# Two chained multi-head cross-attention layers with a second set of context tokens

A Trainium2 kernel in raw Bass, and a series of changes to it. Each change is traced through the code, then its result is given.

Each layer runs one software-pipelined loop over steps `t` on all engines; `due` and `due_group` decide at which step a batch or a group of four heads does each piece of work. In the second layer the tensor engine forms scores for the row maximum (`NAT`), shifted scores (`TR`), a product of the rounded exponentials `PH` with a Gram matrix (`GP`), and the group outputs in `PV`. The scalar engine writes the exponentials into the eight slots of `P` and their rounded copies into the four slots of `PH`; the vector engine forms `PM` and `ZP`, and gpsimd adds the two halves of `ZP` into the ring `ZS`, whose column sums `E21` places in row 21 of each head. In the second layer `Ring` deals out two shared PSUM banks in order and returns the event that frees the bank's earlier holder. Counting semaphores order all of it: an increment rides on the producing instruction, and the consumer waits for a number computed from batch, group or head.

## The inputs

The reference program's inputs, by name, type and shape:

~~~text
x: float32 [16, 256, 320]
ctx_2048: float32 [16, 256, 512]
fside_S_0: float32 [256]
L0_xattn_Wq: float32 [320, 320]
L0_xattn_Wk: float32 [512, 320]
L0_xattn_Wv: float32 [512, 320]
L0_xattn_Wk_ip: float32 [512, 320]
L0_xattn_Wv_ip: float32 [512, 320]
L0_xattn_Wout: float32 [320, 320]
L0_xattn_bout: float32 [320]
L1_xattn_W_q: float32 [320, 320]
L1_xattn_W_k: float32 [512, 320]
L1_xattn_W_v: float32 [512, 320]
L1_xattn_W_k_ip: float32 [512, 320]
L1_xattn_W_v_ip: float32 [512, 320]
L1_xattn_W_out: float32 [320, 320]
L1_xattn_b_out: float32 [320]
~~~

## The kernel

This version passes the check below. Parts that the changes do not touch are left out, as marked.

~~~python
from contextlib import ExitStack
import concourse.bass as bass
from concourse import mybir
F32 = mybir.dt.float32
F32R = mybir.dt.float32r
BF16 = mybir.dt.bfloat16
ALU = mybir.AluOpType
ACT = mybir.ActivationFunctionType
AX = mybir.AxisListType
B, S, C, CD, H, D = 16, 256, 320, 512, 20, 16
T = 256
HG = 4
NGRP = H // HG
SLOT = 32
CK, CC = 112, (0, 112, 208)
TWICE = 3 * CK - C
MT = [(0, 112), (112, 112), (224, 96)]
OF_GROUP = ((0,), (0, 1), (1,), (1, 2), (2,))
KC = CD // 128
Q_PARTS = (0, 1, 0)
K_PARTS = (0, 0, 1)
KQ, KM = 65, 65
STACKS = 2 * len(Q_PARTS)
LEAD = 11
SCALE = float(D) ** -0.5
EPS = 1e-12
NP = 8
T0, T1 = -2 * H, B * H + 3 * H
def due(t, off):
    b, r = divmod(t - off, H)
    return b + 1 if r == 0 and 0 <= b + 1 < B else None
def due_group(t, off):
    g, r = divmod(t - off, HG)
    return g if r == 0 and 0 <= g < B * NGRP else None
class Ring:
    def __init__(self, banks):
        self.banks, self.freed, self.bank = banks, [], {}
    def take(self, key, freed):
        n = len(self.freed)
        self.freed.append(freed)
        self.bank[key] = self.banks[n % len(self.banks)]
        return self.bank[key], self.freed[n - len(self.banks)] if n >= len(self.banks) else None
def product(e, out, pairs):
    for n, (lhs, rhs) in enumerate(pairs):
        ins = e.matmul(out, lhs, rhs, start=(n == 0), stop=(n == len(pairs) - 1))
    return ins
def product3(e, out, lhs, rhs, cut_l, cut_r, chunks):
    return product(e, out, [(cut_l(lhs[i], c), cut_r(rhs[j], c)) for c in range(chunks) for i, j in ((0, 0), (1, 0), (0, 1))])
def semaphores(nc, ctx, tag, names):
    return {n: ctx.enter_context(nc.semaphore(tag + n)) for n in names.split()}
def whole(w_dr):
    return w_dr.rearrange("(k p) n -> p k n", p=128)
def stage(flat, n0, k):
    return flat[:, n0:n0 + k * C].rearrange("p (k n) -> p k n", n=C)
def layer0(nc, ctx, a, parts_h, x1, x1_t):
    NT, NI, NG, NV = 77, T - 77, 2, D + 1
    TRK = KM + 2 * NG
    AT = dict(q=(-9, -5, -1), k=(-8, -4, 0), spill=(-7, -3, 1), x_in=-22, xts=-14, c_in=-15, cts=-1, tl=2, norm=3, g0=3, tpt=4,
              sem=6, v=(10, 14, 18), xb_in=50, num=44, xb=54, hst=48, htl=49, om=(64, 67), y=(65, 68), yt=(70, 71), out=69, out_t=73)
    def sb(name, shape, dt=F32):
        return ctx.enter_context(nc.sbuf_tensor(name + "_0", shape, dt))
    def pair(name, shape):
        return sb(name + "H", shape, F32R), sb(name + "L", shape, F32R)
    def bank(name):
        return ctx.enter_context(nc.psum_tensor(name + "_0", [128, 512], F32))
    WQ, WO = pair("WQ", [128, 3, C]), pair("WO", [128, 3, C])
    WK, WKI = sb("WK", [128, KC, C]), sb("WKI", [128, KC, C])
    WV, WVI = pair("WV", [128, KC, C]), pair("WVI", [128, KC, C])
    BIAS, IDENT, MASK = sb("BIAS", [128, C]), sb("IDENT", [128, 128]), sb("MASK", [128, 2])
    XT, XTS = sb("XT", [128, 3, S]), pair("XTS", [128, 3, S])
    CT, CTS = sb("CT", [128, KC, T]), pair("CTS", [128, KC, T])
    QKF, PARTS = sb("QKF", [128, 3, 2 * S]), sb("PARTS", [128, 3, 2, 2 * S], F32R)
    QS, KS, SEL = sb("QS", [TRK, H, S], F32R), sb("KS", [TRK, H, T], F32R), sb("SEL", [2 * NG, T])
    MX, NH = sb("MX", [128, 2, 2, 8]), sb("NH", [8, 2, 2, S], F32R)
    P, TA, PVS = sb("P", [128, NP, 2 * S]), sb("TA", [128, 2, 2 * S]), sb("PVS", [128, 2 * S])
    ON = sb("ON", [128, 2, 2, 2, H * NV])
    HS, HT, Y, YT, XB = sb("HS", [128, 2, C]), pair("HT", [128, 3, S]), sb("Y", [128, 2, C]), sb("YT", [128, 3, S]), sb("XB", [128, 2, C])
    R1 = sb("R1", [128, 2, 2, H])
    VA, VB = sb("VA", [NT, 2, H, SLOT]), sb("VB", [128, 2, 2, H, SLOT])
    IPONE, G0 = sb("IPONE", [128, H]), sb("G0", [NT, T])
    TPM, TP, TPT = sb("TPM", [128, 4, 2]), sb("TP", [128, 2, NT]), sb("TPT", [NT, S])
    SN, ST, TMP = sb("SN", [128, 2, 2, NI]), sb("ST", [128, 2, 2 * S]), sb("TMP", [128, 2, 2, NI])
    NAT = [bank(f"NAT{k}") for k in range(2)]
    TR = [bank(f"TR{k}") for k in range(2)]
    PV = bank("PV")
# ... lines 86 to 93 left out
    FILLS = 6
# ... lines 95 to 522 left out
        def load_x(b):
            for c, c0 in enumerate(CC):
                e.dma_start(XT[0:CK, c, :], a["x_t"][b, c0:c0 + CK, :]).then_inc(q["x_in"], 16)
        def load_ctx(b):
            e.dma_start(CT[:, :, :], a["ctx_t"][b].rearrange("(k q) t -> q k t", q=128)).then_inc(q["c_in"], 16)
        def spill(b, m):
            m0, mn = MT[m]
            e.wait_ge(q["qk_lo"], 3 * b + m + 1)
            for i in range(2):
                e.dma_start(parts_h[b % 2, i, :, m0:m0 + mn, :].rearrange("j r t -> r j t"),
                            PARTS[0:mn, m, :, i * S:(i + 1) * S].bitcast(F32)).then_inc(q[f"spilled{m}"], 16)
        def stack(b, hg):
            h0, h1 = HG * hg, HG * hg + HG
            for r in range(len(Q_PARTS)):
                for i, dst, parts, n in ((0, QS, Q_PARTS, S), (1, KS, K_PARTS, T)):
                    e.dma_start(dst[16 * r:16 * r + 16, h0:h1, 0:n].bitcast(F32),
                                parts_h[b % 2, i, parts[r], D * h0:D * h1, 0:n].rearrange("(h d) t -> d h t", d=D)).then_inc(q[f"stack{hg}"], 16)
# ... lines 540 to 608 left out
        e.wait_ge(q["store"], 16 * B)
        e.wait_ge(q["store_t"], 48 * B)
        for hg in range(NGRP):
            e.wait_ge(q[f"stack{hg}"], 16 * STACKS * B)
def layer1(nc, ctx, a, parts_h, vall, x1, x1_t, out):
    NT, NI, NV = T - 4, 4, D + 6
    N2 = NT - 128
    TRK = KM + 2
    AT = dict(q=(-3, 1, 5), k=(-2, 2, 6), spill=(-1, 3, 7), x_in=-22, xts=-12, c_in=-18, cts=-6, gr=(4, 8), v=(10, 12), kbd=12, scm=14,
              vip_in=20, vip=32, cmb=46, root=(46, 47, 48, 49), sem=(52, 53, 54), fu=55, tx=(56, 57, 58), ptt=59, ipm=61, hst=64, om=(69, 73), out=75,
              xb_in=59, xb=63)
    ONCE = -12
    NS, NZ, NIP = 4, 6, B * NI
    def sb(name, shape, dt=F32):
        return ctx.enter_context(nc.sbuf_tensor(name + "_1", shape, dt))
    def pair(name, shape):
        return sb(name + "H", shape, F32R), sb(name + "L", shape, F32R)
    def bank(name):
        return ctx.enter_context(nc.psum_tensor(name + "_1", [128, 512], F32))
    WQ, WO = pair("WQ", [128, 3, C]), pair("WO", [128, 3, C])
    WK, WV = pair("WK", [128, KC, C]), pair("WV", [128, KC, C])
    BIAS, IDENT, MASK = sb("BIAS", [128, C]), sb("IDENT", [128, 128]), sb("MASK", [128, 2])
    XT, XTS = sb("XT", [128, 3, S]), pair("XTS", [128, 3, S])
    CT, CTS = sb("CT", [128, KC, T]), pair("CTS", [128, KC, T])
    QKF, PARTS = sb("QKF", [128, 3, 2 * S]), sb("PARTS", [128, 3, 2, 2 * S], F32R)
    QS, KS = sb("QS", [TRK, H, S], F32R), sb("KS", [TRK, H, T], F32R)
    MX, NH = sb("MX", [128, 2, 2, 8]), sb("NH", [4, 2, 2, S], F32R)
    P, PVS = sb("P", [128, NP, 2 * S]), sb("PVS", [128, S])
    PH, PM = sb("PH", [128, NS, 2 * S], F32R), sb("PM", [128, 2, 2 * S])
    ZP, ZS = sb("ZP", [128, 2, 2 * S]), sb("ZS", [128, NZ, S])
    GH, GL = sb("GH", [128, 2, 3, 128], F32R), sb("GL", [128, 2, 3, 128], F32R)
    E21, ONES, HALF = sb("E21", [128, SLOT]), sb("ONES", [128, 128]), sb("HALF", [128, NIP])
    ON = sb("ON", [128, 2, 2, H * NV])
    HS, HT, XB = sb("HS", [128, 2, C]), pair("HT", [128, 3, S]), sb("XB", [128, 2, C])
    RZ = sb("RZ", [128, 2, H])
    VB = sb("VB", [128, 2, 2, H, SLOT])
    KIP, RN = sb("KIP", [128, 3, NIP]), sb("RN", [128, 2, NIP])
    KMASK, KBD = sb("KMASK", [128, 8, 4]), sb("KBD", [128, 3, 8, 4])
    VMASK, VIP, SC = sb("VMASK", [80, C]), sb("VIP", [80, 2, C]), sb("SC", [128, 2, 2, 80])
    NRM, FU, FM, PT = sb("NRM", [128, 4, 2, H]), sb("FU", [128, 5, 2, 80]), sb("FM", [128, 4, 2, H]), sb("PT", [80, S])
    NAT = [bank(f"NAT{k}") for k in range(2)]
    TR = [bank(f"TR{k}") for k in range(2)]
    PV, GP = bank("PV"), bank("GP")
    ring = Ring([bank(f"MISC{k}") for k in range(2)])
    q = semaphores(nc, ctx, "s1_", "w_q w_k w_v w_rest w_sel sel x_in c_in xn_in spilled0 spilled1 spilled2 stack0 stack1 stack2 stack3 "
                   "stack4 mrow0 mrow1 store fill clear clear_q w_hi w_lo xt_hi xt_lo ct_hi ct_lo qk qk_f qk_hi qk_lo gr vc gh gl w_ip once once_s once_q rn "
                   "vall_out vip_in kbd scm sc vip vm v nat mx mxt nh nm tr exp ph pm gp zp zs pv pvs ont on cmb nrm fu fexp tx "
                   "ptt pt ipm hs hst ht_hi ht_lo om y xb")
    flat = P[:, :, :].rearrange("p r n -> p (r n)")
    q_raw, k_raw, v_raw = stage(flat, 0, 3), stage(flat, 3 * C, KC), stage(flat, (3 + KC) * C, KC)
    o_raw = stage(PM[:, :, :].rearrange("p r n -> p (r n)"), 0, 3)
    ki_raw = stage(ON[:, :, :, :].rearrange("p b a n -> p (b a n)"), 0, KC)
    vi_raw = stage(ZS[:, :, :].rearrange("p r n -> p (r n)"), 0, KC)
    once = XB[:, :, :].rearrange("p a n -> p (a n)")
    CIP, SQ = (once[:, n * KC * NIP:(n + 1) * KC * NIP].rearrange("p (k n) -> p k n", n=NIP) for n in range(2))
    VALL = HS[0:NIP, 0, :]
    rows = PV[0:4, S:2 * S]
    SEL = VIP[0:2, 0, 0:T]
    FILLS = 10
    block = ctx.enter_context(nc.Block())
    def heads_of(b):
        return ON[:, b % 2, :, :].rearrange("p a (h s) -> p a h s", s=NV)
    @block.tensor
    def _(e):
        for t in range(T0, T1):
            s = t + LEAD
            if 0 <= s < B * H:
                b, h = divmod(s, H)
                if s == 0:
                    e.wait_ge(q["w_rest"], 8 * 16)
                    e.wait_ge(q["sel"], 16)
                    e.wait_ge(q["fill"], FILLS)
                if h % HG == 0:
                    e.wait_ge(q[f"stack{h // HG}"], 16 * STACKS * (b + 1))
                if s >= 2:
                    e.wait_ge(q["mx"], s - 1)
                for i in range(2):
                    ins = e.matmul(NAT[s % 2][:, i * T:(i + 1) * T], QS[0:KQ, h, i * 128:(i + 1) * 128],
                                   KS[0:KQ, h, :], start=True, stop=True)
                ins.then_inc(q["nat"], 1)
            g = due_group(t, HG - LEAD + 1)
            if g is not None:
                if g:
                    e.wait_ge(q["nm"], g)
                if g >= 4:
                    e.wait_ge(q["pvs"], g - 3)
                e.wait_ge(q["mx"], HG * g + HG)
                for i in range(2):
                    ins = e.transpose(rows[:, i * 128:(i + 1) * 128], MX[:, g % 2, i, 0:4], IDENT[:, :])
                ins.then_inc(q["mxt"], 1)
            s = t
            if 0 <= s < B * H:
# ... lines 701 to 703 left out
                if s >= 2:
                    e.wait_ge(q["exp"], s - 1)
                for i in range(2):
                    ins = e.matmul(TR[s % 2][:, i * S:(i + 1) * S], KS[0:TRK, h, i * 128:(i + 1) * 128],
                                   QS[0:TRK, h, :], start=True, stop=True)
                ins.then_inc(q["tr"], 1)
            s = t - 2
            if 0 <= s < B * H:
                b, h = divmod(s, H)
                p, k = b % 2, s % NS
                if h == 0:
                    e.wait_ge(q["gl"], 3 * (b + 1))
                e.wait_ge(q["ph"], s + 1)
                if s:
                    e.wait_ge(q["zp"], s)
                p0, p1 = PH[:, k, 0:S], PH[0:N2, k, S:2 * S]
                product(e, GP[:, 0:S], [(GH[:, p, 0, :], p0), (GL[:, p, 0, :], p0)])
                product(e, GP[:, S:2 * S], [(GH[:, p, 1, :], p0), (GL[:, p, 1, :], p0), (GH[0:N2, p, 2, :], p1),
                                            (GL[0:N2, p, 2, :], p1)]).then_inc(q["gp"], 1)
            g = due_group(t, HG + 3)
            if g is not None:
                b, hg = divmod(g, NGRP)
                heads = [(j, HG * hg + j, (HG * g + j) % NP) for j in range(HG)]
                if hg == 0:
                    e.wait_ge(q["v"], 2 * (b + 1))
                    e.wait_ge(q["vc"], 2 * (b + 1))
                e.wait_ge(q["exp"], HG * g + HG)
                if g:
                    e.wait_ge(q["pvs"], g)
                e.wait_ge(q["nm"], min(g + 4, B * NGRP))
                e.wait_ge(q["zs"], HG * g + HG)
                for i in range(2):
                    for j, h, r in heads:
                        e.matmul(PV[SLOT * j:SLOT * (j + 1), 0:S], VB[:, b % 2, i, h, :], P[:, r, i * S:(i + 1) * S],
                                 start=i == 0, stop=False)
                for j, h, r in heads:
                    ins = e.matmul(PV[SLOT * j:SLOT * (j + 1), 0:S], E21[:, :], ZS[:, (HG * g + j) % NZ, :], start=False, stop=True)
                ins.then_inc(q["pv"], 1)
            for m, off in enumerate(AT["k"]):
                b = due(t, off)
                if b is not None:
                    (m0, mn), k = MT[m], ring.bank["qk", b, m]
                    if m == 0:
                        if b == 0:
                            e.wait_ge(q["w_lo"], 2)
                        e.wait_ge(q["ct_lo"], b + 1)
                    product3(e, k[0:mn, S:S + NT], WK, CTS, lambda w, c: w[:, c, m0:m0 + mn], lambda x, c: x[:, c, 0:NT], KC).then_inc(q["qk"], 1)
            g = due_group(t, HG + 5)
            if g is not None:
                k, free = ring.take(("on", g), (q["on"], g + 1))
                e.wait_ge(*free)
                e.wait_ge(q["pvs"], g + 1)
                for i in range(2):
                    ins = e.transpose(k[:, i * 128:(i + 1) * 128], PVS[:, i * 128:(i + 1) * 128], IDENT[:, :])
                ins.then_inc(q["ont"], 1)
            b = due(t, AT["ptt"])
            if b is not None:
                k, free = ring.take(("ptt", b), (q["pt"], b + 1))
                e.wait_ge(*free)
                e.wait_ge(q["fu"], 10 * b + 10)
                for i in range(2):
                    ins = e.transpose(k[0:80, i * 128:(i + 1) * 128], FU[:, 1, i, :], IDENT[:, :])
                ins.then_inc(q["ptt"], 1)
            b = due(t, AT["ipm"])
            if b is not None:
                for i in range(2):
                    k, free = ring.take(("ipm", b, i), (q["hs"], 2 * b + i + 1))
                    e.wait_ge(*free)
                    if i == 0:
                        e.wait_ge(q["pt"], b + 1)
                        e.wait_ge(q["vip"], b + 1)
                    e.matmul(k[:, 0:C], PT[:, i * 128:(i + 1) * 128], VIP[:, b % 2, :], start=True, stop=True).then_inc(q["ipm"], 1)
            b = due(t, AT["hst"])
            if b is not None:
# ... lines 778 to 838 left out
            if t == ONCE:
# ... lines 840 to 846 left out
                e.wait_ge(*free)
                product(e, k[0:NIP, 0:C], [(CIP[:, c, :], vi_raw[:, c, :]) for c in range(KC)]).then_inc(q["once"], 1)
                k, free = ring.take("rnm", (q["rn"], 1))
                e.wait_ge(*free)
                e.wait_ge(q["once_q"], 1)
                e.wait_ge(q["fill"], FILLS)
                product(e, k[:, 0:NIP], [(ONES[:, :], SQ[:, c, :]) for c in range(KC)]).then_inc(q["once"], 1)
    @block.scalar
    def _(e):
# ... lines 856 to 867 left out
        for t in range(T0, T1):
            g = due_group(t, HG - LEAD + 1)
            if g is not None:
                if g >= 2:
                    e.wait_ge(q[f"mrow{g % 2}"], 32 * (g // 2))
                e.wait_ge(q["mxt"], g + 1)
                e.mul(NH[0:4, g % 2, 0, :], rows, -1.0).then_inc(q["nh"], 1)
            s = t
            if 0 <= s < B * H:
                if s >= NP and s % HG == 0:
                    e.wait_ge(q["pv"], (s - NP) // HG + 1)
                if s == 0:
                    e.wait_ge(q["w_lo"], 4)
                e.wait_ge(q["tr"], s + 1)
                e.activation(P[:, s % NP, :], TR[s % 2][:, :], ACT.Exp, scale=SCALE).then_inc(q["exp"], 1)
                if s >= NS:
                    e.wait_ge(q["gp"], s - NS + 1)
                e.wait_ge(q["exp"], s + 1)
                e.copy(PH[:, s % NS, :], P[:, s % NP, :]).then_inc(q["ph"], 1)
            g = due_group(t, HG + 3)
            if g is not None:
                if g:
                    e.wait_ge(q["ont"], g)
                e.wait_ge(q["pv"], g + 1)
                e.copy(PVS[:, :], PV[:, 0:S]).then_inc(q["pvs"], 1)
            for m, off in enumerate(AT["k"]):
                b = due(t, off)
                if b is not None:
                    mn, k = MT[m][1], ring.bank["qk", b, m]
                    if b and m == 0:
                        e.wait_ge(q["qk_lo"], 3 * b)
                        e.wait_ge(q["scm"], b)
                    if b:
                        e.wait_ge(q[f"spilled{m}"], 32 * b)
# ... lines 902 to 905 left out
            if g is not None:
                b, hg = divmod(g, NGRP)
                if b >= 2 and hg == 0:
                    e.wait_ge(q["hs"], 2 * (b - 1))
                e.wait_ge(q["ont"], g + 1)
                e.copy(ON[:, b % 2, :, :].rearrange("p a (h s) -> p a h s", s=NV)[:, :, HG * hg:HG * hg + HG, :],
                       ring.bank["on", g][:, 0:256].rearrange("p (v h s) -> p v h s", v=2, s=SLOT)[:, :, :, 0:NV]).then_inc(q["on"], 1)
            b = due(t, AT["fu"])
            if b is not None:
                if b:
                    e.wait_ge(q["fu"], 10 * b)
                e.wait_ge(q["fu"], 10 * b + 5)
                e.activation(FU[:, 4, :, :], FU[:, 3, :, :], ACT.Exp).then_inc(q["fexp"], 1)
            b = due(t, AT["ptt"])
            if b is not None:
                if b:
                    e.wait_ge(q["ipm"], 2 * b)
                e.wait_ge(q["ptt"], b + 1)
                e.copy(PT[:, :], ring.bank["ptt", b][0:80, 0:S]).then_inc(q["pt"], 1)
            b = due(t, AT["hst"])
            if b is not None:
# ... lines 927 to 957 left out
            for n, off in enumerate(AT["v"]):
                b = due(t, off)
                if b is not None:
                    w_n = (128, N2)[n]
                    e.wait_ge(q["vm"], 2 * b + n + 1)
                    e.copy(VB[0:w_n, b % 2, n, :, 0:D], ring.bank["v", b, n][0:w_n, 0:C].rearrange("p (h d) -> p h d", d=D)).then_inc(q["v"], 1)
            b = due(t, AT["cts"])
            if b is not None:
                if b:
                    e.wait_ge(q["vm"], 2 * b)
                e.wait_ge(q["c_in"], 16 * (b + 1))
                e.copy(CTS[0][:, :, :], CT[:, :, :]).then_inc(q["ct_hi"], 1)
            if t == ONCE:
                e.wait_ge(q["once"], 1)
                k = ring.bank["kip"]
                e.copy(KIP[0:112, 0:2, :], k[0:112, 0:2 * NIP].rearrange("p (m n) -> p m n", m=2)).then_inc(q["once_s"], 1)
                e.copy(KIP[0:96, 2, :], k[0:96, 2 * NIP:3 * NIP]).then_inc(q["once_s"], 1)
                e.wait_ge(q["once"], 2)
                e.copy(VALL, ring.bank["vall"][0:NIP, 0:C]).then_inc(q["once_s"], 1)
    @block.vector
    def _(e):
# ... lines 979 to 983 left out
        e.wait_ge(q["w_hi"], 1)
        e.tensor_tensor(WQ[1][0:CK, :, :], q_raw[0:CK, :, :], WQ[0][0:CK, :, :].bitcast(F32), ALU.subtract).then_inc(q["w_lo"], 1)
        e.wait_ge(q["w_hi"], 2)
        e.tensor_tensor(WK[1][:, :, :], k_raw, WK[0][:, :, :].bitcast(F32), ALU.subtract).then_inc(q["w_lo"], 1)
        e.wait_ge(q["w_hi"], 3)
        e.tensor_tensor(WV[1][:, :, :], v_raw, WV[0][:, :, :].bitcast(F32), ALU.subtract).then_inc(q["w_lo"], 1)
        e.wait_ge(q["w_hi"], 4)
        e.tensor_tensor(WO[1][0:CK, :, :], o_raw[0:CK, :, :], WO[0][0:CK, :, :].bitcast(F32), ALU.subtract).then_inc(q["w_lo"], 1)
        e.memset(VB[:, :, :, :, :], 0.0).then_inc(q["fill"], 1)
        e.memset(GH[:, :, :, :].bitcast(F32), 0.0).then_inc(q["fill"], 1)
        e.memset(GL[:, :, :, :].bitcast(F32), 0.0).then_inc(q["fill"], 1)
        e.memset(E21[:, :], 0.0).then_inc(q["fill"], 1)
        e.memset(ONES[:, :], 1.0).then_inc(q["fill"], 1)
        e.memset(HALF[:, :], 0.5).then_inc(q["fill"], 1)
        e.memset(KBD[:, :, :, :], 0.0).then_inc(q["fill"], 1)
        e.wait_ge(q["fill"], 7)
        e.memset(E21[:, 21:22], 1.0).then_inc(q["fill"], 1)
        e.memset(VB[:, :, 0, :, D:D + 1], 1.0).then_inc(q["fill"], 1)
        e.memset(VB[0:N2, :, 1, :, D:D + 1], 1.0).then_inc(q["fill"], 1)
        for t in range(T0, T1):
            s = t + LEAD
            if 0 <= s < B * H:
                b, h = divmod(s, H)
                g, j, k = s // HG, h % HG, s % 2
                if j == 0 and g >= 2:
                    e.wait_ge(q["mxt"], g - 1)
                e.wait_ge(q["nat"], s + 1)
                e.tensor_reduce(MX[:, g % 2, :, j], NAT[k][:, :].rearrange("p (a t) -> p a t", a=2)[:, :, 0:NT], AX.X,
                                ALU.max).then_inc(q["mx"], 1)
            s = t - 2
            if 0 <= s < B * H:
                if s >= 2:
                    e.wait_ge(q["zs"], s - 1)
                e.wait_ge(q["pm"], s + 1)
                e.wait_ge(q["gp"], s + 1)
                e.tensor_tensor(ZP[:, s % 2, :], GP[:, :], PM[:, s % 2, :], ALU.mult).then_inc(q["zp"], 1)
            s = t - 1
            if 0 <= s < B * H:
                if s >= 2:
                    e.wait_ge(q["zp"], s - 1)
                e.wait_ge(q["ph"], s + 1)
                e.scalar_tensor_tensor(PM[:, s % 2, :], P[:, s % NP, :], 2.0, PH[:, s % NS, :].bitcast(F32), ALU.mult,
                                       ALU.subtract).then_inc(q["pm"], 1)
            g = due_group(t, HG - LEAD + 1)
            if g is not None:
                e.wait_ge(q["nh"], g + 1)
                e.scalar_tensor_tensor(NH[0:4, g % 2, 1, :], rows, -1.0, NH[0:4, g % 2, 0, :].bitcast(F32), ALU.mult, ALU.subtract).then_inc(q["nm"], 1)
            b = due(t, AT["cmb"])
            if b is not None:
                if b:
                    e.wait_ge(q["tx"], b)
                    e.wait_ge(q["nrm"], 4 * b)
                e.wait_ge(q["on"], NGRP * (b + 1))
                e.reciprocal(RZ[:, :, :], heads_of(b)[:, :, :, D]).then_inc(q["cmb"], 1)
                e.tensor_scalar(NRM[:, 0, :, :], heads_of(b)[:, :, :, D + 5], 0.0, None, ALU.max).then_inc(q["cmb"], 1)
            F = [FU[:, k, :, :].rearrange("p a (h n) -> p a h n", n=4) for k in range(5)]
            b = due(t, AT["sem"][0])
            if b is not None:
                e.wait_ge(q["nrm"], 4 * b + 4)
                e.wait_ge(q["cmb"], 6 * b + 2)
                e.tensor_tensor(NRM[:, 2, :, :], NRM[:, 1, :, :], RZ[:, :, :], ALU.mult).then_inc(q["cmb"], 1)
                e.wait_ge(q["cmb"], 6 * b + 3)
                e.tensor_scalar(NRM[:, 2, :, :], NRM[:, 2, :, :], EPS, None, ALU.max).then_inc(q["cmb"], 1)
                e.wait_ge(q["cmb"], 6 * b + 4)
                e.reciprocal(NRM[:, 3, :, :], NRM[:, 2, :, :]).then_inc(q["cmb"], 1)
                e.wait_ge(q["cmb"], 6 * b + 5)
                e.scalar_tensor_tensor(NRM[:, 3, :, :], NRM[:, 3, :, :], 0.5, RZ[:, :, :], ALU.mult, ALU.mult).then_inc(q["cmb"], 1)
            b = due(t, AT["sem"][1])
            if b is not None:
                e.wait_ge(q["cmb"], 6 * b + 6)
                e.tensor_tensor(F[0], heads_of(b)[:, :, :, D + 1:D + 5], NRM[:, 3, :, :].unsqueeze(3).broadcast_to([128, 2, H, 4]),
                                ALU.mult).then_inc(q["fu"], 1)
                if b == 0:
                    e.wait_ge(q["rn"], 3)
                if b:
                    e.wait_ge(q["ptt"], b)
                e.wait_ge(q["fu"], 10 * b + 1)
                e.tensor_tensor(FU[:, 1, :, :].rearrange("p a (h n) -> p (a h) n", n=4), FU[:, 0, :, :].rearrange("p a (h n) -> p (a h) n", n=4),
                                RN[:, 1, NI * b:NI * b + NI].unsqueeze(1).broadcast_to([128, 2 * H, 4]), ALU.mult).then_inc(q["fu"], 1)
            b = due(t, AT["sem"][2])
            if b is not None:
# ... lines 1065 to 1114 left out
            for n, off in enumerate(AT["gr"]):
                b = due(t, off)
                if b is not None:
# ... lines 1118 to 1121 left out
                    if n == 0:
                        e.tensor_tensor(GL[:, p, 0, :], k[:, 0:128], GH[:, p, 0, :].bitcast(F32), ALU.subtract).then_inc(q["gl"], 1)
                        e.scalar_tensor_tensor(GL[:, p, 1, 0:N2], k[:, 128:NT], 2.0, GH[:, p, 1, 0:N2].bitcast(F32), ALU.mult,
                                               ALU.subtract).then_inc(q["gl"], 1)
                    else:
                        e.tensor_tensor(GL[0:N2, p, 2, 0:N2], k[0:N2, 0:N2], GH[0:N2, p, 2, 0:N2].bitcast(F32), ALU.subtract).then_inc(q["gl"], 1)
            b = due(t, AT["kbd"])
            if b is not None:
                if b == 0:
                    e.wait_ge(q["once_s"], 2)
                if b:
                    e.wait_ge(q["scm"], b)
                own = KIP[:, :, NI * b:NI * b + NI]
                e.tensor_tensor(KBD[0:112, 0:2, :, :], KMASK[0:112, :, :].unsqueeze(1).broadcast_to([112, 2, 8, 4]),
                                own[0:112, 0:2, :].unsqueeze(2).broadcast_to([112, 2, 8, 4]), ALU.mult).then_inc(q["kbd"], 1)
                e.tensor_tensor(KBD[0:96, 2, :, :], KMASK[0:96, :, :], own[0:96, 2, :].unsqueeze(1).broadcast_to([96, 8, 4]),
                                ALU.mult).then_inc(q["kbd"], 1)
            b = due(t, AT["scm"])
            if b is not None:
                e.wait_ge(q["scm"], b + 1)
                e.tensor_scalar(SC[:, b % 2, :, :], ring.bank["scm", b][:, 0:160].rearrange("p (a n) -> p a n", a=2), SCALE, None,
                                ALU.mult).then_inc(q["sc"], 1)
            if t == ONCE:
                e.wait_ge(q["once"], 3)
                e.tensor_copy(RN[:, 0, :], ring.bank["rnm"][:, 0:NIP]).then_inc(q["rn"], 1)
            if t == ONCE + 1:
                e.wait_ge(q["once_q"], 2)
# ... lines 1149 to 1151 left out
    @block.gpsimd
    def _(e):
        e.memset(QS[32:64, :, :].bitcast(F32), 0.0).then_inc(q["clear_q"], 1)
        e.memset(QS[64:65, :, :].bitcast(F32), 0.0).then_inc(q["clear_q"], 1)
        e.wait_ge(q["clear_q"], 2)
        for c in range(3):
            e.wait_ge(q["xt_hi"], c + 1)
            e.tensor_tensor(XTS[1][0:CK, c, :], XT[0:CK, c, :], XTS[0][0:CK, c, :].bitcast(F32), ALU.subtract).then_inc(q["xt_lo"], 1)
        for t in range(T0, T1):
            s = t - 2
            if 0 <= s < B * H:
                if s == 0:
                    e.wait_ge(q["once"], 2)
                if s >= NZ:
                    e.wait_ge(q["pv"], (s - NZ) // HG + 1)
                e.wait_ge(q["zp"], s + 1)
                e.tensor_tensor(ZS[:, s % NZ, :], ZP[:, s % 2, 0:S], ZP[:, s % 2, S:2 * S], ALU.add).then_inc(q["zs"], 1)
            for m, off in enumerate(AT["k"]):
                b = due(t, off)
                if b is not None:
                    mn = MT[m][1]
                    e.wait_ge(q["qk_hi"], 3 * b + m + 1)
                    e.tensor_tensor(PARTS[0:mn, m, 1, 0:S + NT], QKF[0:mn, m, 0:S + NT], PARTS[0:mn, m, 0, 0:S + NT].bitcast(F32), ALU.subtract).then_inc(q["qk_lo"], 1)
            b = due(t, AT["xb"])
            if b is not None:
                e.wait_ge(q["xn_in"], 16 * (b + 1))
                e.tensor_tensor(XB[:, :, :], XB[:, :, :], BIAS[:, :].unsqueeze(1).broadcast_to([128, 2, C]), ALU.add).then_inc(q["xb"], 1)
            for n, off in enumerate(AT["root"]):
                b = due(t, off)
                if b is not None:
                    i, h0 = n // 2, n % 2 * (H // 2)
                    if n == 0:
                        if b == 0:
                            e.wait_ge(q["fill"], FILLS)
                        else:
                            e.wait_ge(q["cmb"], 6 * b)
                        e.wait_ge(q["cmb"], 6 * b + 2)
                    e.tensor_tensor(NRM[:, 1, i, h0:h0 + H // 2], NRM[:, 0, i, h0:h0 + H // 2], HALF[:, 0:H // 2], ALU.pow).then_inc(q["nrm"], 1)
            for c in range(3):
                b = due(t, AT["xts"] + c)
                if b:
                    if c == 0:
                        e.wait_ge(q["qk"], 3 * b)
                    e.wait_ge(q["xt_hi"], 3 * b + c + 1)
                    e.tensor_tensor(XTS[1][0:CK, c, :], XT[0:CK, c, :], XTS[0][0:CK, c, :].bitcast(F32), ALU.subtract).then_inc(q["xt_lo"], 1)
            b = due(t, AT["cts"])
            if b is not None:
                if b:
                    e.wait_ge(q["vm"], 2 * b)
                e.wait_ge(q["ct_hi"], b + 1)
                e.tensor_tensor(CTS[1][:, :, :], CT[:, :, :], CTS[0][:, :, :].bitcast(F32), ALU.subtract).then_inc(q["ct_lo"], 1)
            b = due(t, AT["vip"])
            if b is not None:
                e.wait_ge(q["vip_in"], 16 * (b + 1))
                e.tensor_tensor(VIP[:, b % 2, :], VIP[:, b % 2, :], VMASK[:, :], ALU.mult).then_inc(q["vip"], 1)
            if t == ONCE - 1:
                e.wait_ge(q["w_ip"], 48)
# ... lines 1209 to 1214 left out
    def _(e):
        def load_x(b):
            for c, c0 in enumerate(CC):
                e.dma_start(XT[0:CK, c, :], x1_t[b, c0:c0 + CK, :]).then_inc(q["x_in"], 16)
        def load_ctx(b):
            e.dma_start(CT[:, :, :], a["ctx_t"][b].rearrange("(k q) t -> q k t", q=128)).then_inc(q["c_in"], 16)
        def spill(b, m):
            m0, mn = MT[m]
            e.wait_ge(q["qk_lo"], 3 * b + m + 1)
            for i, n in enumerate((S, NT)):
                e.dma_start(parts_h[b % 2, i, :, m0:m0 + mn, 0:n].rearrange("j r t -> r j t"),
                            PARTS[0:mn, m, :, i * S:i * S + n].bitcast(F32)).then_inc(q[f"spilled{m}"], 16)
        def stack(b, hg):
            h0, h1 = HG * hg, HG * hg + HG
            for r in range(len(Q_PARTS)):
                for i, dst, parts, n in ((0, QS, Q_PARTS, S), (1, KS, K_PARTS, NT)):
                    e.dma_start(dst[16 * r:16 * r + 16, h0:h1, 0:n].bitcast(F32),
                                parts_h[b % 2, i, parts[r], D * h0:D * h1, 0:n].rearrange("(h d) t -> d h t", d=D)).then_inc(q[f"stack{hg}"], 16)
# ... lines 1233 to 1255 left out
        for t in range(T0, T1):
            g = due_group(t, HG - LEAD + 1)
            if g is not None:
                b, hg = divmod(g, NGRP)
                e.wait_ge(q["nm"], g + 1)
                for part in range(2):
                    e.dma_start(QS[KM + part:KM + part + 1, HG * hg:HG * hg + HG, :].bitcast(F32),
                                NH[0:HG, g % 2, part, :].bitcast(F32)).then_inc(q[f"mrow{g % 2}"], 16)
            g = due_group(t, -4 * HG)
            if g is not None:
# ... lines 1266 to 1268 left out
                if b:
                    e.wait_ge(q["tr"], HG * (g - NGRP) + HG)
                stack(b, hg)
            for m, off in enumerate(AT["spill"]):
# ... lines 1273 to 1277 left out
                    spill(b, m)
            if t == ONCE:
                e.wait_ge(q["once_s"], 3)
                e.dma_start(vall, VALL).then_inc(q["vall_out"], 16)
            b = due(t, AT["vip_in"])
            if b is not None:
                if b == 0:
                    e.wait_ge(q["vall_out"], 16)
                    e.wait_ge(q["sel"], 16)
                if b:
                    e.wait_ge(q["vip"], b)
                if b >= 2:
                    e.wait_ge(q["ipm"], 2 * (b - 1))
                e.dma_start(VIP[:, b % 2, :], vall[NI * b:NI * b + NI, :].unsqueeze(0).broadcast_to([H, NI, C])).then_inc(q["vip_in"], 16)
            b = due(t, AT["xb_in"])
            if b is not None:
                if b:
                    e.wait_ge(q["store"], 16 * b)
                else:
                    e.wait_ge(q["once"], 3)
                e.dma_start(XB[:, :, :], x1[b].rearrange("(a q) c -> q a c", q=128)).then_inc(q["xn_in"], 16)
            b = due(t, AT["out"])
# ... lines 1300 to 1313 left out
def build(nc, a, out):
    x1 = nc.dram_tensor("x1", (B, S, C), F32, kind="Internal").ap()
    x1_t = nc.dram_tensor("x1_t", (B, C, S), F32, kind="Internal").ap()
    parts = nc.dram_tensor("qk_parts", (2, 2, 2, C, S), F32, kind="Internal").ap()
    vall = nc.dram_tensor("v_ip", (B * 4, C), F32, kind="Internal").ap()
    with ExitStack() as ctx:
        layer0(nc, ctx, a, parts, x1, x1_t)
    with ExitStack() as ctx:
        layer1(nc, ctx, a, parts, vall, x1, x1_t, out)
def kernel(**inputs):
# ... lines 1324 to 1347 left out
    for name, v in arr.items():
        arrays[f"in_{name}"] = v
        args[name] = nc.dram_tensor(f"in_{name}", v.shape, mybir.dt.from_np(v.dtype), kind="ExternalInput").ap()
    out = nc.dram_tensor("out_0", (B, S, C), F32, kind="ExternalOutput").ap()
# ... lines 1352 to 1355 left out
~~~

## The check

Each version is built for the chip and then run in the instruction-level simulator with its race detector on. The run must end, and the outputs must be finite and agree with the reference within bounds. A version can fail by a data race (a PSUM bank conflict among them), a semaphore race, a deadlock, NaN or inf, wrong values, a read of memory that it has not written, or a refusal by the build. The simulator fills memory that was never written with NaN and refuses most reads of bytes that still belong to an earlier tile.

## Change 1, to the kernel above

~~~diff
--- before.py
+++ after.py
@@ -618,7 +618,7 @@
               vip_in=20, vip=32, cmb=46, root=(46, 47, 48, 49), sem=(52, 53, 54), fu=55, tx=(56, 57, 58), ptt=59, ipm=61, hst=64, om=(69, 73), out=75,
               xb_in=59, xb=63)
     ONCE = -12
-    NS, NZ, NIP = 4, 6, B * NI
+    NS, NZ, NIP = 4, 5, B * NI
     def sb(name, shape, dt=F32):
         return ctx.enter_context(nc.sbuf_tensor(name + "_1", shape, dt))
     def pair(name, shape):
@@ -635,7 +635,7 @@
     MX, NH = sb("MX", [128, 2, 2, 8]), sb("NH", [4, 2, 2, S], F32R)
     P, PVS = sb("P", [128, NP, 2 * S]), sb("PVS", [128, S])
     PH, PM = sb("PH", [128, NS, 2 * S], F32R), sb("PM", [128, 2, 2 * S])
-    ZP, ZS = sb("ZP", [128, 2, 2 * S]), sb("ZS", [128, NZ, S])
+    ZP = sb("ZP", [128, NZ, 2 * S])
     GH, GL = sb("GH", [128, 2, 3, 128], F32R), sb("GL", [128, 2, 3, 128], F32R)
     E21, ONES, HALF = sb("E21", [128, SLOT]), sb("ONES", [128, 128]), sb("HALF", [128, NIP])
     ON = sb("ON", [128, 2, 2, H * NV])
@@ -652,13 +652,13 @@
     ring = Ring([bank(f"MISC{k}") for k in range(2)])
     q = semaphores(nc, ctx, "s1_", "w_q w_k w_v w_rest w_sel sel x_in c_in xn_in spilled0 spilled1 spilled2 stack0 stack1 stack2 stack3 "
                    "stack4 mrow0 mrow1 store fill clear clear_q w_hi w_lo xt_hi xt_lo ct_hi ct_lo qk qk_f qk_hi qk_lo gr vc gh gl w_ip once once_s once_q rn "
-                   "vall_out vip_in kbd scm sc vip vm v nat mx mxt nh nm tr exp ph pm gp zp zs pv pvs ont on cmb nrm fu fexp tx "
+                   "vall_out vip_in kbd scm sc vip vm v nat mx mxt nh nm tr exp ph pm gp zp pv pvs ont on cmb nrm fu fexp tx "
                    "ptt pt ipm hs hst ht_hi ht_lo om y xb")
     flat = P[:, :, :].rearrange("p r n -> p (r n)")
     q_raw, k_raw, v_raw = stage(flat, 0, 3), stage(flat, 3 * C, KC), stage(flat, (3 + KC) * C, KC)
     o_raw = stage(PM[:, :, :].rearrange("p r n -> p (r n)"), 0, 3)
     ki_raw = stage(ON[:, :, :, :].rearrange("p b a n -> p (b a n)"), 0, KC)
-    vi_raw = stage(ZS[:, :, :].rearrange("p r n -> p (r n)"), 0, KC)
+    vi_raw = stage(ZP[:, :, :].rearrange("p r n -> p (r n)"), 0, KC)
     once = XB[:, :, :].rearrange("p a n -> p (a n)")
     CIP, SQ = (once[:, n * KC * NIP:(n + 1) * KC * NIP].rearrange("p (k n) -> p k n", n=NIP) for n in range(2))
     VALL = HS[0:NIP, 0, :]
@@ -720,7 +720,7 @@
                 product(e, GP[:, 0:S], [(GH[:, p, 0, :], p0), (GL[:, p, 0, :], p0)])
                 product(e, GP[:, S:2 * S], [(GH[:, p, 1, :], p0), (GL[:, p, 1, :], p0), (GH[0:N2, p, 2, :], p1),
                                             (GL[0:N2, p, 2, :], p1)]).then_inc(q["gp"], 1)
-            g = due_group(t, HG + 3)
+            g = due_group(t, HG + 2)
             if g is not None:
                 b, hg = divmod(g, NGRP)
                 heads = [(j, HG * hg + j, (HG * g + j) % NP) for j in range(HG)]
@@ -731,13 +731,15 @@
                 if g:
                     e.wait_ge(q["pvs"], g)
                 e.wait_ge(q["nm"], min(g + 4, B * NGRP))
-                e.wait_ge(q["zs"], HG * g + HG)
+                e.wait_ge(q["zp"], HG * g + HG)
                 for i in range(2):
                     for j, h, r in heads:
                         e.matmul(PV[SLOT * j:SLOT * (j + 1), 0:S], VB[:, b % 2, i, h, :], P[:, r, i * S:(i + 1) * S],
                                  start=i == 0, stop=False)
-                for j, h, r in heads:
-                    ins = e.matmul(PV[SLOT * j:SLOT * (j + 1), 0:S], E21[:, :], ZS[:, (HG * g + j) % NZ, :], start=False, stop=True)
+                for i in range(2):
+                    for j, h, r in heads:
+                        ins = e.matmul(PV[SLOT * j:SLOT * (j + 1), 0:S], E21[:, :], ZP[:, (HG * g + j) % NZ, i * S:(i + 1) * S],
+                                       start=False, stop=i == 1)
                 ins.then_inc(q["pv"], 1)
             for m, off in enumerate(AT["k"]):
                 b = due(t, off)
@@ -1012,11 +1014,13 @@
                                 ALU.max).then_inc(q["mx"], 1)
             s = t - 2
             if 0 <= s < B * H:
-                if s >= 2:
-                    e.wait_ge(q["zs"], s - 1)
+                if s >= NZ:
+                    e.wait_ge(q["pv"], (s - NZ) // HG + 1)
                 e.wait_ge(q["pm"], s + 1)
                 e.wait_ge(q["gp"], s + 1)
-                e.tensor_tensor(ZP[:, s % 2, :], GP[:, :], PM[:, s % 2, :], ALU.mult).then_inc(q["zp"], 1)
+                if s == 0:
+                    e.wait_ge(q["once"], 2)
+                e.tensor_tensor(ZP[:, s % NZ, :], GP[:, :], PM[:, s % 2, :], ALU.mult).then_inc(q["zp"], 1)
             s = t - 1
             if 0 <= s < B * H:
                 if s >= 2:
@@ -1158,14 +1162,6 @@
             e.wait_ge(q["xt_hi"], c + 1)
             e.tensor_tensor(XTS[1][0:CK, c, :], XT[0:CK, c, :], XTS[0][0:CK, c, :].bitcast(F32), ALU.subtract).then_inc(q["xt_lo"], 1)
         for t in range(T0, T1):
-            s = t - 2
-            if 0 <= s < B * H:
-                if s == 0:
-                    e.wait_ge(q["once"], 2)
-                if s >= NZ:
-                    e.wait_ge(q["pv"], (s - NZ) // HG + 1)
-                e.wait_ge(q["zp"], s + 1)
-                e.tensor_tensor(ZS[:, s % NZ, :], ZP[:, s % 2, 0:S], ZP[:, s % 2, S:2 * S], ALU.add).then_inc(q["zs"], 1)
             for m, off in enumerate(AT["k"]):
                 b = due(t, off)
                 if b is not None:
~~~

The change drops `ZS` and the gpsimd add, makes `ZP` a ring of five slots whose two halves the tensor engine sums through `E21`, and issues the `PV` products one step earlier. Two things are to be checked: whether the `pv` wait keeps each `ZP` slot intact until its products have read it without blocking the engines in a circle, and whether gpsimd's remaining work stays ordered without its per-head waits.

The write of `ZP[:, s % NZ, :]` at vector step s+2 replaces head s-5, of group `(s - 5) // 4`. It waits for `pv` at that group plus one, raised by the last `E21` matmul; the Trainium skill's page "TensorE: Matmul & The Clock Gate" states that matmuls complete in program order, so all the group's reads are over. Group g's products, at step 4g+6, await `zp` 4g+4 (vector step 4g+5), `pvs` g (scalar step 4g+3) and `nm` g+4. That `nm` belongs to vector step 4g+6, behind a `ZP` write needing `pv` g and a `gp` issued above the `PV` products. `pv` g+1 is first asked for at step 4g+7, by vector and by scalar's `PVS` copy, so no circle closes.

`vi_raw` takes 1280 of 2560 columns, and head 0 waits for `once` 2. Five 2048-byte slots equal the 4096 + 6144 bytes replaced.

On gpsimd the remaining work has waits of its own, among them `qk_hi`, `xn_in`, `cmb`, `xt_hi`, `ct_hi`, `vip_in`, `w_ip`. Each later `VIP` load waits for `vip` b, raised behind gpsimd's previous `vip_in` wait, so two loads' counts never mix.

Verdict: it passes the check.

Result: the version passed the check.

## Change 2, to the kernel above

This one passes the check and is taken as given; a later change starts from it.

~~~diff
--- before.py
+++ after.py
@@ -615,7 +615,7 @@
     N2 = NT - 128
     TRK = KM + 2
     AT = dict(q=(-3, 1, 5), k=(-2, 2, 6), spill=(-1, 3, 7), x_in=-22, xts=-12, c_in=-18, cts=-6, gr=(4, 8), v=(10, 12), kbd=12, scm=14,
-              vip_in=20, vip=32, cmb=46, root=(46, 47, 48, 49), sem=(52, 53, 54), fu=55, tx=(56, 57, 58), ptt=59, ipm=61, hst=64, om=(69, 73), out=75,
+              vip_in=20, vip=26, cmb=46, root=(46, 47, 48, 49), sem=(50, 51, 52), fu=53, tx=(54, 55, 56), ptt=56, ipm=59, hst=62, om=(69, 73), out=75,
               xb_in=59, xb=63)
     ONCE = -12
     NS, NZ, NIP = 4, 6, B * NI
@@ -1284,8 +1284,6 @@
                 if b == 0:
                     e.wait_ge(q["vall_out"], 16)
                     e.wait_ge(q["sel"], 16)
-                if b:
-                    e.wait_ge(q["vip"], b)
                 if b >= 2:
                     e.wait_ge(q["ipm"], 2 * (b - 1))
                 e.dma_start(VIP[:, b % 2, :], vall[NI * b:NI * b + NI, :].unsqueeze(0).broadcast_to([H, NI, C])).then_inc(q["vip_in"], 16)
~~~

## Change 3, on top of change 2

~~~diff
--- before.py
+++ after.py
@@ -615,7 +615,7 @@
     N2 = NT - 128
     TRK = KM + 2
     AT = dict(q=(-3, 1, 5), k=(-2, 2, 6), spill=(-1, 3, 7), x_in=-22, xts=-12, c_in=-18, cts=-6, gr=(4, 8), v=(10, 12), kbd=12, scm=14,
-              vip_in=20, vip=26, cmb=46, root=(46, 47, 48, 49), sem=(50, 51, 52), fu=53, tx=(54, 55, 56), ptt=56, ipm=59, hst=62, om=(69, 73), out=75,
+              vip_in=20, vip=32, cmb=46, root=(46, 47, 48, 49), sem=(52, 53, 54), fu=55, tx=(56, 57, 58), ptt=59, ipm=61, hst=64, om=(69, 73), out=75,
               xb_in=59, xb=63)
     ONCE = -12
     NS, NZ, NIP = 4, 6, B * NI
~~~

The change returns `vip` and the chain from `sem` to `hst` to the original steps, while the `VIP` DMA keeps having no wait on `vip`. Two things are to be checked: whether gpsimd's `zs` work orders its `vip_in` wait for each batch before the next DMA is issued, and whether the `ipm` wait alone protects the half of `VIP` that the DMA overwrites.

With this line every entry of `AT` equals the kernel's, so the one difference left from that kernel is the missing wait on `vip`. Load b is issued at step 20b and brings `vip_in` to 16(b+1); gpsimd awaits that at step 20b+12. Its `zs` add for head 20b+14, at step 20b+16, stands behind that wait. The vector engine's `ZP` write for head 20b+16, at step 20b+18, waits for `zs` 20b+15, and the `nm` of group 5b+6 follows in the same step. The queue issuing the DMAs waits for `nm` 5b+7 at step 20b+18, two steps before load b+1. Gpsimd has therefore passed its wait before `vip_in` can rise again.

Load b fills `VIP[:, b % 2, :]`, held before by batch b-2. That batch's two `ipm` matmuls bring the count to 2(b-1), the number awaited, and the first of them waited for `vip` b-1, so gpsimd's in-place product is finished too. Load 1 goes to half 1, while batch 0's load, product and matmuls all use half 0. Taking a wait away closes no circle.

Verdict: it passes the check.

Result: the version passed the check.

## Change 4, on top of change 1

~~~diff
--- before.py
+++ after.py
@@ -615,7 +615,7 @@
     N2 = NT - 128
     TRK = KM + 2
     AT = dict(q=(-3, 1, 5), k=(-2, 2, 6), spill=(-1, 3, 7), x_in=-22, xts=-12, c_in=-18, cts=-6, gr=(4, 8), v=(10, 12), kbd=12, scm=14,
-              vip_in=20, vip=32, cmb=46, root=(46, 47, 48, 49), sem=(52, 53, 54), fu=55, tx=(56, 57, 58), ptt=59, ipm=61, hst=64, om=(69, 73), out=75,
+              vip_in=20, vip=26, cmb=46, root=(46, 47, 48, 49), sem=(50, 51, 52), fu=53, tx=(54, 55, 56), ptt=56, ipm=59, hst=62, om=(69, 73), out=75,
               xb_in=59, xb=63)
     ONCE = -12
     NS, NZ, NIP = 4, 5, B * NI
@@ -652,7 +652,7 @@
     ring = Ring([bank(f"MISC{k}") for k in range(2)])
     q = semaphores(nc, ctx, "s1_", "w_q w_k w_v w_rest w_sel sel x_in c_in xn_in spilled0 spilled1 spilled2 stack0 stack1 stack2 stack3 "
                    "stack4 mrow0 mrow1 store fill clear clear_q w_hi w_lo xt_hi xt_lo ct_hi ct_lo qk qk_f qk_hi qk_lo gr vc gh gl w_ip once once_s once_q rn "
-                   "vall_out vip_in kbd scm sc vip vm v nat mx mxt nh nm tr exp ph pm gp zp pv pvs ont on cmb nrm fu fexp tx "
+                   "vall_out vip_in kbd scm sc vip vm v nat mx mxt nh nm tr exp ph pm gp zp pm_q pv pvs ont on cmb nrm fu fexp tx "
                    "ptt pt ipm hs hst ht_hi ht_lo om y xb")
     flat = P[:, :, :].rearrange("p r n -> p (r n)")
     q_raw, k_raw, v_raw = stage(flat, 0, 3), stage(flat, 3 * C, KC), stage(flat, (3 + KC) * C, KC)
@@ -885,8 +885,8 @@
                 if s >= NS:
                     e.wait_ge(q["gp"], s - NS + 1)
                 e.wait_ge(q["exp"], s + 1)
-                e.copy(PH[:, s % NS, :], P[:, s % NP, :]).then_inc(q["ph"], 1)
-            g = due_group(t, HG + 3)
+                e.mul(PH[:, s % NS, :], P[:, s % NP, :], 0.5).then_inc(q["ph"], 1)
+            g = due_group(t, HG + 2)
             if g is not None:
                 if g:
                     e.wait_ge(q["ont"], g)
@@ -999,7 +999,7 @@
         e.memset(HALF[:, :], 0.5).then_inc(q["fill"], 1)
         e.memset(KBD[:, :, :, :], 0.0).then_inc(q["fill"], 1)
         e.wait_ge(q["fill"], 7)
-        e.memset(E21[:, 21:22], 1.0).then_inc(q["fill"], 1)
+        e.memset(E21[:, 21:22], 4.0).then_inc(q["fill"], 1)
         e.memset(VB[:, :, 0, :, D:D + 1], 1.0).then_inc(q["fill"], 1)
         e.memset(VB[0:N2, :, 1, :, D:D + 1], 1.0).then_inc(q["fill"], 1)
         for t in range(T0, T1):
@@ -1017,6 +1017,7 @@
                 if s >= NZ:
                     e.wait_ge(q["pv"], (s - NZ) // HG + 1)
                 e.wait_ge(q["pm"], s + 1)
+                e.wait_ge(q["pm_q"], s + 1)
                 e.wait_ge(q["gp"], s + 1)
                 if s == 0:
                     e.wait_ge(q["once"], 2)
@@ -1026,8 +1027,7 @@
                 if s >= 2:
                     e.wait_ge(q["zp"], s - 1)
                 e.wait_ge(q["ph"], s + 1)
-                e.scalar_tensor_tensor(PM[:, s % 2, :], P[:, s % NP, :], 2.0, PH[:, s % NS, :].bitcast(F32), ALU.mult,
-                                       ALU.subtract).then_inc(q["pm"], 1)
+                e.tensor_tensor(PM[:, s % 2, 0:S], P[:, s % NP, 0:S], PH[:, s % NS, 0:S].bitcast(F32), ALU.subtract).then_inc(q["pm"], 1)
             g = due_group(t, HG - LEAD + 1)
             if g is not None:
                 e.wait_ge(q["nh"], g + 1)
@@ -1162,6 +1162,14 @@
             e.wait_ge(q["xt_hi"], c + 1)
             e.tensor_tensor(XTS[1][0:CK, c, :], XT[0:CK, c, :], XTS[0][0:CK, c, :].bitcast(F32), ALU.subtract).then_inc(q["xt_lo"], 1)
         for t in range(T0, T1):
+            s = t - 1
+            if 0 <= s < B * H:
+                if s == 0:
+                    e.wait_ge(q["w_lo"], 4)
+                if s >= 2:
+                    e.wait_ge(q["zp"], s - 1)
+                e.wait_ge(q["ph"], s + 1)
+                e.tensor_tensor(PM[:, s % 2, S:2 * S], P[:, s % NP, S:2 * S], PH[:, s % NS, S:2 * S].bitcast(F32), ALU.subtract).then_inc(q["pm_q"], 1)
             for m, off in enumerate(AT["k"]):
                 b = due(t, off)
                 if b is not None:
@@ -1280,8 +1288,6 @@
                 if b == 0:
                     e.wait_ge(q["vall_out"], 16)
                     e.wait_ge(q["sel"], 16)
-                if b:
-                    e.wait_ge(q["vip"], b)
                 if b >= 2:
                     e.wait_ge(q["ipm"], 2 * (b - 1))
                 e.dma_start(VIP[:, b % 2, :], vall[NI * b:NI * b + NI, :].unsqueeze(0).broadcast_to([H, NI, C])).then_inc(q["vip_in"], 16)
~~~

The change halves `PH`, splits `PM` between vector and gpsimd with a new `pm_q`, sets `E21` to 4.0, retimes several steps and drops the wait on `vip`. Two things are to be checked: whether `PH`, `PM` and `E21` together still give the same quadratic term, and whether gpsimd's waits order its `PM` half and its `vip_in` counts against the other engines.

Call the halved `PH` h and write P = 2h + r. Both halves of `PM` are now P - h = h + r, `GP` is Gh, and the 4.0 in `E21` gives 4hGh + 4rGh. Before, `PH` was 2h, since halving is exact, and `PM` was 2P - 2h = 2h + 2r, which gives the same 4hGh + 4rGh.

Gpsimd writes columns `S:2 * S` and vector `0:S`, so no element has two writers. `o_raw` lies in `PM`, and head 0 waits for `w_lo` 4, raised after `o_raw` is last subtracted. Head s waits for `zp` s-1, past the read of head s-2 in the same slot, and `ZP` waits for `pm` and `pm_q`. A `P` slot is reused after `pv`, whose products awaited `zp`, hence `pm_q`. A `PH` slot is rewritten for head s after `tr` s+1, which is issued behind the wait of head s-3's `gp` for `zp` s-3, hence behind gpsimd's read for head s-4.

Gpsimd awaits `vip_in` for batch b at step 20b+6. Its `pm_q` for head 20b+16 lies behind that; vector awaits it before the `nm` 5b+7 that the DMA queue awaits at step 20b+18, ahead of load b+1 at 20b+20. The `ipm` wait guards the half being overwritten. `sem[0]` at 50 still follows the last `root` at 49. The `PVS` copy of group g, now at scalar step 4g+6, stands below the `nh`, `exp` and `ph` work that the group's `PV` products await.

Verdict: it passes the check.

Result: the version passed the check.

## Change 5, on top of change 4

~~~diff
--- before.py
+++ after.py
@@ -1027,7 +1027,8 @@
                 if s >= 2:
                     e.wait_ge(q["zp"], s - 1)
                 e.wait_ge(q["ph"], s + 1)
-                e.tensor_tensor(PM[:, s % 2, 0:S], P[:, s % NP, 0:S], PH[:, s % NS, 0:S].bitcast(F32), ALU.subtract).then_inc(q["pm"], 1)
+                e.scalar_tensor_tensor(PM[:, s % 2, :], P[:, s % NP, :], 2.0, PH[:, s % NS, :].bitcast(F32), ALU.mult,
+                                       ALU.subtract).then_inc(q["pm"], 1)
             g = due_group(t, HG - LEAD + 1)
             if g is not None:
                 e.wait_ge(q["nh"], g + 1)
~~~

The change makes the vector engine compute all of `PM` as twice `P` minus `PH`, while gpsimd's subtraction into the upper half of `PM` stays. Two things are to be checked: whether every element of a `PM` slot has one ordered writer before `ZP` is formed, and whether `PM`, the halved `PH` and the 4.0 in `E21` together give the intended quadratic term.

The vector statement now writes `PM[:, s % 2, :]`, columns 0 to 511 of the slot. The gpsimd statement writes `PM[:, s % 2, S:2 * S]`, columns 256 to 511 of the same slot, at the same step s+1. For head 0 vector waits for `ph` at 1; gpsimd waits for `w_lo` at 4 and `ph` at 1. Vector raised `w_lo` in the weight subtractions ahead of its loop, so that count places gpsimd only behind those. Vector raises `pm` and gpsimd raises `pm_q`, and both are awaited by the `ZP` write, but neither writer awaits the other. A single `ph` increment releases both, and the upper half of `PM` has two unordered writers at the first head: a data race.

The values are a second fault. With `PH` at P/2, vector leaves 1.5·P where gpsimd leaves 0.5·P. In columns 0 to 255, which only vector writes, 4.0 times 0.5 times 1.5 makes the quadratic term three times too large. The race is met first, because it arises at head 0, before any output exists to be compared.

Verdict: it fails with a data race.

Result: the version failed with a data race.

~~~text
RaceCondition: Single-core race (core 0)
WRITE(PM_1) without proper synchronization with prior op WRITE(PM_1) which is DVE instruction #2250, but this WRITE is only synchronized with DVE instructions through #2245.
Prior Instruction I-27041 : DVE TensorScalarPtr wait:S[s1_ph]>=1 out=[dt.float32@PM_1_set:[[1024, 128], [1, 512]]] in=[dt.float32@P_1_set:[[4096, 128], [1, 512]], 2, dt.float32@PH_1_set:[[2048, 128], [1, 512]]] op0=AluOpType.mult reverse0=False op1=AluOpType.subtract reverse1=False apply_transpose=False is_tensor_scalar_addr=False is_scalar_tensor_tensor=True is_tensor_tensor_scan=False negate_second_output=False  update:S[s1_pm]++1
[cut]
~~~
